# A change to a kernel

A Trainium2 kernel in raw Bass. Each change is traced through the code before it is run; then its result is given, and at the end why.

## The inputs

From the reference program:

~~~python
kernel_name = 'mk_seq_preln_d1_jaxref_r4_d07f15'
_drawn_inputs = setup_inputs
def setup_inputs(seed: int=0):
    np.random.seed(seed)
    _w = jnp.asarray
    def _L0_attn_setup():
        import jax, jax.numpy as jnp
        import numpy as np
        D_MODEL = 256
        NUM_HEADS = 16
        D_HEAD = 64
        N_CTX = 512
        BATCH = 2
        SEQ = 512
        NEG = 10000000000.0
        key = jax.random.key(seed)
        kx, kk, kq, kv, ko = jax.random.split(key, 5)
        s = 1.0 / np.sqrt(D_MODEL)
        x = jax.random.normal(kx, (BATCH, SEQ, D_MODEL), dtype=jnp.float32)
        W_K = jax.random.normal(kk, (NUM_HEADS, D_HEAD, D_MODEL), dtype=jnp.float32) * s
        W_Q = jax.random.normal(kq, (NUM_HEADS, D_HEAD, D_MODEL), dtype=jnp.float32) * s
        W_V = jax.random.normal(kv, (NUM_HEADS, D_HEAD, D_MODEL), dtype=jnp.float32) * s
        W_O = jax.random.normal(ko, (D_MODEL, D_HEAD * NUM_HEADS), dtype=jnp.float32) * s
        return {'x': x, 'W_K': W_K, 'W_Q': W_Q, 'W_V': W_V, 'W_O': W_O}
    _L0_attn_in = _L0_attn_setup()
    def _L0_ffn_setup():
        import jax, jax.numpy as jnp
        import numpy as np
        NUM_EXPERTS = 8
        TOP_K = 2
        D_MODEL = 256
        EXPERT_CAP = 128
        B, S = (4, 512)
        key = jax.random.key(seed)
        ks = jax.random.split(key, 4)
        scale = 1.0 / np.sqrt(D_MODEL)
        x = jax.random.normal(ks[0], (B, S, D_MODEL), dtype=jnp.float32)
        gate_w = jax.random.normal(ks[1], (D_MODEL, NUM_EXPERTS), dtype=jnp.float32) * scale
        w1 = jax.random.normal(ks[2], (NUM_EXPERTS, D_MODEL, EXPERT_CAP), dtype=jnp.float32) * scale
        b1 = jnp.zeros((NUM_EXPERTS, EXPERT_CAP), dtype=jnp.float32)
        w2 = jax.random.normal(ks[3], (NUM_EXPERTS, EXPERT_CAP, D_MODEL), dtype=jnp.float32) * (1.0 / np.sqrt(EXPERT_CAP))
        b2 = jnp.zeros((NUM_EXPERTS, D_MODEL), dtype=jnp.float32)
        return {'x': x, 'gate_w': gate_w, 'w1': w1, 'b1': b1, 'w2': w2, 'b2': b2}
    _L0_ffn_in = _L0_ffn_setup()
    _d = {'L0_attn_x': _L0_attn_in['x'], 'L0_attn_W_K': _L0_attn_in['W_K'], 'L0_attn_W_Q': _L0_attn_in['W_Q'], 'L0_attn_W_V': _L0_attn_in['W_V'], 'L0_attn_W_O': _L0_attn_in['W_O'], 'L0_ffn_gate_w': _L0_ffn_in['gate_w'], 'L0_ffn_w1': _L0_ffn_in['w1'], 'L0_ffn_b1': _L0_ffn_in['b1'], 'L0_ffn_w2': _L0_ffn_in['w2'], 'L0_ffn_b2': _L0_ffn_in['b2']}
    _x0 = _d['L0_attn_x']
    _d['L0_attn_x'] = jax.random.normal(jax.random.fold_in(jax.random.key(seed), 1), (8, 512, 256), dtype=_x0.dtype)
    del _x0
    return _d
def setup_inputs(seed=0):
    import zlib
    import numpy as np
    out = dict(_drawn_inputs(seed))
    spreads = {'L0_ffn_b1': (0.0, 0.1), 'L0_ffn_b2': (0.0, 0.1)}
    factors = {}
    for name, (base, spread) in spreads.items():
        noise = np.random.default_rng([zlib.crc32(name.encode()), seed]).standard_normal(out[name].shape)
        drawn = base * np.exp(spread * noise) if base else spread * noise
        out[name] = jnp.asarray(drawn.astype(out[name].dtype))
    for name, factor in factors.items():
        out[name] = (out[name] * factor).astype(out[name].dtype)
    return out
~~~

## The kernel

This version passes the check below. Parts that the changes do not touch are left out, as marked.

~~~python
from contextlib import ExitStack
import concourse.bass as bass
from concourse import mybir
ALU = mybir.AluOpType
ACT = mybir.ActivationFunctionType
AX = mybir.AxisListType
F32 = mybir.dt.float32
F32R = mybir.dt.float32r
P = 128
BANK = 512
NEG = 10000000000.0
EPS = 1e-5
# ... lines 13 to 16 left out
def wait(eng, sem, b, per_batch, k):
    if isinstance(b, int):
        if b * per_batch + k > 0:
            eng.wait_ge(sem, b * per_batch + k)
    else:
        eng.wait_ge(sem, b * per_batch + k)
def wait_alone(eng, sem, b, per_batch, k, passed):
    wait(eng, sem, b, per_batch, k)
    if not isinstance(b, int):
        eng.sem_inc(passed, 1)
def build_layer(nc, x, wq_t, wk_t, wv_t, wo_t, gate_w, w1, b1_t, w2, b2, out):
    NB, SEQ, D = x.shape
    F = wq_t.shape[1]
    NE, _, CAP = w1.shape
    DH = 64
    NH = F // DH
    NPAIR = NH // 2
    NT = SEQ // P
    NC = D // P
    NG = F // P
    HALF = NPAIR // 2
    SCALE = DH ** -0.5
    SW = P * NT * (NT + 1) // 2
    WSZ = NC * F
    assert SEQ == BANK and CAP == P and NC * F == NG * D == NE * NC * CAP == NE * D
    assert NT == 4 and NPAIR == 8 and NC == 2 and NB % 2 == 0 and NE == 8
    S_AT = [P * t * (t + 1) // 2 for t in range(NT)]
    PT_AT = {0: 0, 1: 512, 3: 896, 2: 1024}
    PT_UNITS = [((0,), 512), ((1, 3), 512), ((2,), 256)]
    SC_UNITS = [((3,), (0,)), ((2,), (0,)), ((1, 0), (0, 256))]
# ... lines 47 to 52 stand in the diff
    with ExitStack() as ctx:
        def sb(name, shape, dt=F32):
            return ctx.enter_context(nc.sbuf_tensor(name, shape, dt))
        def bank(name):
            return ctx.enter_context(nc.psum_tensor(name, [P, BANK], F32))
        def sem(name):
            return ctx.enter_context(nc.semaphore(name))
        x_sb = sb("x_sb", [P, NB * NT * D])
        w_split = sb("w_split", [P, 4 * 2 * WSZ], F32R)
        xnT = sb("xnT", [P, 2, 2, NC, SEQ], F32R)
        xn = sb("xn", [P, NT, D])
        k_dup = sb("k_dup", [P, 2, 2, 2, SEQ], F32R)
        q_stk = sb("q_stk", [P, 2, 2, SEQ], F32R)
        v_sb = sb("v_sb", [P, NT, F])
        s_sb = sb("s_sb", [P, 2, SW])
        pt_sb = sb("pt_sb", [P, 2, 2, SW])
        zT = sb("zT", [P, 2, HALF, SEQ], F32R)
        mask = sb("mask", [P, SEQ])
        ident = sb("ident", [P, P])
# ... lines 72 to 81 left out
        gate_raw = sb("gate_raw", [P, NC, 32])
        gates_w = sb("gates_w", [P, 2, NC, 32], F32R)
# ... lines 84 to 91 left out
        before = sb("before", [P, NE, NE])
# ... lines 93 to 98 left out
        def w_part(i, part):
            return w_split[:, (2 * i + part) * WSZ:(2 * i + part + 1) * WSZ]
        wk, wq, wv = ([w_part(i, r).rearrange("p (c f) -> p c f", c=NC) for r in range(2)] for i in range(3))
        wo = [w_part(3, r).rearrange("p (g d) -> p g d", g=NG) for r in range(2)]
        w1s = [w_part(0, r).rearrange("p (e c h) -> p e c h", e=NE, c=NC) for r in range(2)]
        w2s = [w_part(1, r).rearrange("p (e d) -> p e d", e=NE) for r in range(2)]
        b2s = [w_part(2, 0)[:, r * D:(r + 1) * D] for r in range(2)]
        selT = [w_part(2, 0)[:, 2 * D + r * SEQ:2 * D + (r + 1) * SEQ] for r in range(2)]
        w1_raw = v_sb[:, :, 0:SEQ]
        spare = xn[:, :, :].rearrange("p t d -> p (t d)")
# ... lines 109 to 111 left out
        logitT = spare[0:32, 0:SEQ]
        b2_raw = spare[:, 768:768 + D]
        h_sb = [s_sb[:, r, 0:SEQ] for r in range(2)]
        h_sel = [pt_sb[:, 1, r, 0:SEQ] for r in range(2)]
        h_hi = [k_dup[:, 0, r, 0, :] for r in range(2)]
        h_lo = [k_dup[:, 0, r, 1, :] for r in range(2)]
        kq_bank = bank("kq_bank")
        aux_bank = bank("aux_bank")
        sc_bank = [bank(f"sc_bank{i}") for i in range(3)]
        pt_bank = [bank(f"pt_bank{i}") for i in range(2)]
        z_bank = bank("z_bank")
        up_bank = [kq_bank, pt_bank[0]]
        mask_bank = [pt_bank[1], z_bank]
        y_bank = sc_bank[0:2]
        route_bank = sc_bank[2]
        d_x0 = sem("d_x0")
        d_x1 = sem("d_x1")
        d_x = sem("d_x")
        d_w = [sem(f"d_attn_w{i}") for i in range(4)]
        d_small = sem("d_small")
        d_w1, d_w2, d_b2 = sem("d_w1"), sem("d_w2"), sem("d_b2")
        d_dup = sem("d_dup")
# ... lines 134 to 139 stand in the diff
        xn_ready = sem("xn_ready")
        aux_ready, aux_free = sem("aux_ready"), sem("aux_free")
        xn_hi = sem("xn_hi")
        xn_lo = sem("xn_lo")
        kq_ready = sem("kq_ready")
        kq_hi, kq_lo = sem("kq_hi"), sem("kq_lo")
        v_ready = sem("v_ready")
        sc_ready = sem("sc_ready")
        sc_masked = sem("sc_masked")
        exp_done = sem("exp_done")
        inv_done = sem("inv_done")
        p_ready = sem("p_ready")
        pt_ready = sem("pt_ready")
        pt_copied = sem("pt_copied")
        z_ready = sem("z_ready")
# ... lines 155 to 189 left out
        LOGITS_AT, LOGIT_BACK_AT, SELT_AT = 3, 3, 7
        GATES_AT, SELECT_AT = 5, 6
        ROUTE = 12
        ROUTE_HEAD, ROUTE_GATES, ROUTE_COMPARE, ROUTE_SELECT = 2, 5, 6, 10
        def wait_z_used(eng, b, p):
            if p >= 0:
                wait(eng, aux_ready, b, AUX, aux_k(b, (K_O1 if p < HALF else K_O0)[1]) + 1)
            elif isinstance(b, int):
                wait(eng, aux_ready, b - 1, AUX, aux_k(b - 1, K_O0[1]) + 1)
            else:
                wait(eng, aux_ready, b, AUX, aux_k(b, K_O0[1]) + 1 - AUX)
        block = ctx.enter_context(nc.Block())
        def batches(eng, body):
            with eng.Fori(1, NB - 2, 2) as i:
                body(i, 1)
# ... lines 205 to 225 stand in the diff
                sp.dma_start(x_tiles(b, 0, NT).rearrange("p (t d) -> p t d", t=NT),
                             x[b].rearrange("(t p) d -> p t d", p=P)).then_inc(d_x, 16)
            sp.dma_start(b1_sb[:, :], b1_t).then_inc(d_small, 16)
            sp.wait_ge(const_set, 7)
            sp.dma_start(gate_raw[:, :, 0:NE], gate_w.rearrange("(c p) e -> p c e", p=P)).then_inc(d_small, 16)
            def duplicate(b, per, k, buf):
                wait_alone(sp, kq_lo, b, 2 * per, 2 * k + 1, passed)
                wait(sp, d_dup, b, 32 * per, 32 * k)
                for head, (src, dst) in enumerate(((0, 64), (64, 0))):
                    sp.dma_start(k_dup[dst:dst + 64, buf, head, :, :].bitcast(F32),
                                 k_dup[src:src + 64, buf, head, :, :].bitcast(F32)).then_inc(d_dup, 16)
            def batch(b, first_pair=1, last_pair=NPAIR):
                for p in range(first_pair, last_pair + 1):
                    duplicate(b, NPAIR, p, p % 2)
            duplicate(0, 0, 0, 0)
            batch(0)
            batches(sp, lambda b, q: batch(b))
            batch(NB - 1, last_pair=NPAIR - 2)
            sp.wait_ge(z_ready, NPAIR * (NB - 1) + HALF)
            for a in range(NT):
                sp.dma_start(w1_raw[:, a, :].rearrange("p (e c h) -> p e c h", e=2, c=NC),
                             w1[2 * a:2 * a + 2].rearrange("e (c p) h -> p e c h", p=P)).then_inc(d_w1, 16)
            sp.wait_ge(zero_set, 1)
            for t in range(NT):
                sp.dma_start(b2_raw[32 * t:32 * t + NE, :], b2).then_inc(d_b2, 16)
            batch(NB - 1, NPAIR - 1, NPAIR - 1)
            sp.wait_ge(moe_w_lo, 1)
            for a in range(NT):
                sp.dma_start(w1_raw[:, a, :].rearrange("p (e d) -> p e d", e=2),
                             w2[2 * a:2 * a + 2].rearrange("e p d -> p e d")).then_inc(d_w2, 16)
            with sp.Fori(0, NB) as m:
                sp.wait_ge(res_ready, 2 * m + 2)
                sp.dma_start(out[span(m, 1)].rearrange("b (t p) d -> p (b t) d", p=P),
                             x_tiles(m, 0, NT).rearrange("p (t d) -> p t d", t=NT)).then_inc(d_out, 16)
            sp.wait_ge(d_out, 16 * NB)
        @block.gpsimd
        def _(pool):
            pool.memset(minus_half[:, :], -0.5).then_inc(const_set, 1)
            pool.memset(euler[:, :], EULER).then_inc(const_set, 1)
            pool.memset(ident[:, :], 0.0).then_inc(const_set, 1)
# ... lines 266 to 270 left out
            pool.affine_select(out=ident[:, :], in_=ident[:, :], compare_op=ALU.not_equal, fill=1.0,
                               base=0, pattern=[[-1, P]], channel_multiplier=1).then_inc(const_set, 1)
            pool.affine_select(out=mask[:, SEQ - P:SEQ], in_=mask[:, SEQ - P:SEQ], compare_op=ALU.is_ge,
# ... lines 274 to 284 left out
                pool.tensor_scalar(var_moe[:, :], mv_moe[:, :, 1], EPS, None, ALU.add)\
                    .then_inc(moe_pool_step, 1)
                wait(pool, moe_pool_step, c, 2, 2 * k + 1)
                pool.tensor_tensor(rstd_moe[:, span(b * NT, NT)], var_moe[:, :], minus_half[:, :], ALU.pow)\
                    .then_inc(moe_pool_step, 1)
                wait(pool, moe_pool_step, c, 2, 2 * k + 2)
                wait(pool, mean_moe_ready, c, 1, k + 1)
                pool.tensor_tensor(shift_moe[:, span(b * NT, NT)], mean_moe[:, :], rstd_moe[:, span(b * NT, NT)],
                                   ALU.mult).then_inc(rstd_moe_ready, 1)
            def route_exp_part(m, k):
                wait(pool, route_step, m, ROUTE, ROUTE * k + ROUTE_HEAD)
                pool.tensor_tensor(gate[:, :, :].rearrange("p t e -> p (t e)"), euler[:, :],
                                   logit[:, :, :].rearrange("p t e -> p (t e)"), ALU.pow).then_inc(route_exp, 1)
            def batch(b, q):
# ... lines 299 to 304 stand in the diff
            pool.memset(b2_raw, 0.0).then_inc(zero_set, 1)
            rsqrt_moe(NB - 1, -1)
            route_exp_part(0, 0)
            for count, src, hi, lo in ((2, w1_raw, w_part(1, 0).rearrange("p (a n) -> p a n", a=NT),
                                        w_part(1, 1).rearrange("p (a n) -> p a n", a=NT)),
                                       (3, b2_raw, b2s[0], b2s[1])):
                pool.wait_ge(moe_w_hi, count)
                pool.tensor_tensor(lo, src, hi.bitcast(F32), ALU.subtract).then_inc(moe_w_lo, 1)
            rsqrt_moe(NB, -1)
            route_exp_part(0, 1)
            batches(pool, lambda m, q: route_exp_part(m, 1))
        @block.scalar
        def _(act):
# ... lines 318 to 329 stand in the diff
                wait(act, d_dup, b, 32 * NPAIR, 32 * (p - 1))
                for head in range(2):
                    r = slice(64 * head, 64 * head + 64)
                    last = act.activation(k_dup[r, buf, head, 0, :], kq_bank[r, :], ACT.Copy)
                last.then_inc(kq_hi, 1)
            def q_hi(b, p, buf):
                wait(act, kq_ready, b, 2 * NPAIR, 2 * p + 2)
                for head in range(2):
                    r = slice(64 * head, 64 * head + 64)
                    last = act.activation(q_stk[r, buf, head, :], kq_bank[r, :], ACT.Copy)
                last.then_inc(kq_hi, 1)
            def exps(b, h, order):
                for t in order:
                    wait(act, sc_masked, b, 4 * NH, 4 * h + NT - t)
                    s = s_sb[:, h % 2, S_AT[t]:S_AT[t] + P * (t + 1)]
                    act.activation(s, s, ACT.Exp, bias=neg_max[:, h % 2, t:t + 1], scale=-1.0,
                                   accum_out=row_sum[:, h % 2, t:t + 1]).then_inc(exp_done, 1)
            def pt_copy(b, h, unit):
# ... lines 348 to 354 left out
                act.activation(pt_sb[:, pair % 2, h % 2, at:at + width], pt_bank[n % 2][:, 0:width], ACT.Copy)\
                   .then_inc(pt_copied, 1)
            def z_part(b, p):
                wait(act, z_ready, b, NPAIR, p + 1)
                wait_z_used(act, b, p)
                act.activation(zT[:, 0, p % HALF, :], z_bank[:, :], ACT.Copy).then_inc(z_hi, 1)
            def normalise_moe(c, k, aux, ka, tiles=range(NT)):
                wait(act, norm_step, c, 1, k + 1)
                wait(act, aux_ready, *aux, ka)
                for t in tiles:
                    last = act.activation(xn[:, t, :], x_tiles(c + k, t, 1), ACT.Identity,
                                          bias=shift_now[:, t:t + 1], scale=rstd_now[:, t:t + 1])
                if NT - 1 in tiles:
                    last.then_inc(xn_ready, 1)
            def batch(b, q, first=False, last=False):
                for p in range(NPAIR):
                    for ab in range(2):
                        h = 2 * p + ab
                        slot = (p, ab)
                        if ab == 0 and not (first and p < 2):
                            z_part(b, p - 2)
                        if not (last and p == NPAIR - 1):
# ... lines 377 to 383 stand in the diff
                            if slot == after(XNT_SLOTS[u]):
                                xnt_hi(b, AUX, aux_k(b, K_XNT[u]), u, 1 - q)
                        if last and slot == after(LOGIT_SLOT):
                            logitT_copy(0, 0, aux_bank)
# ... lines 388 to 393 stand in the diff
                            exps(b, h, (3,))
                        exps(b, h, (2,))
                        if has_prev:
                            pt_copy(b, h - 1, 1)
# ... lines 398 to 403 stand in the diff
                            prepare_experts(slot)
            def prepare_experts(slot):
                if slot == GATES_SLOT:
                    weight_hi(2, gate_raw[:, :, :], gates_w[:, 0], d_small, 32, gates_hi)
                    for t in range(NT):
                        r = slice(32 * t, 32 * t + 32)
                        last = act.activation(pick[r, :], ident[r, 32 * t:32 * t + NE], ACT.Copy)
                    last.then_inc(pick_ready, 1)
                if slot == W1_SLOT:
                    weight_hi(0, w1_raw, w_part(0, 0).rearrange("p (a n) -> p a n", a=NT), d_w1, 16 * NT, moe_w_hi)
                    for buf in range(2):
                        act.activation(selT[buf].rearrange("p (a n) -> p a n", a=2),
                                       mask[:, 0:SEQ // 2].unsqueeze(1).broadcast_to([P, 2, SEQ // 2]), ACT.Copy)
                if slot == W2_SLOT:
                    weight_hi(1, w1_raw, w_part(1, 0).rearrange("p (a n) -> p a n", a=NT), d_w2, 16 * NT, moe_w_hi)
                    weight_hi(2, b2_raw, b2s[0], d_b2, 16 * NT, moe_w_hi)
# ... lines 420 to 437 stand in the diff
            z_part(NB, -2)
            for unit in range(3):
                pt_copy(NB, -1, unit)
            z_part(NB, -1)
            def selT_copy(m, k, q):
                wait(act, route_ready, m, 3, 3 * k + 3)
                for t in range(NT):
                    act.activation(selT[q][32 * t:32 * t + 32, t * P:(t + 1) * P],
                                   route_bank[32 * t:32 * t + 32, 0:P], ACT.Copy).then_inc(selT_ready, 1)
            def experts(m, q, last=False):
                for e in range(NE):
                    wait(act, up_ready, m, NE, e + 1)
                    wait(act, h_sel_ready, m, NE, e - 1)
                    act.activation(h_sb[e % 2], up_bank[e % 2][:, :], ACT.Gelu, bias=b1_sb[:, e:e + 1])\
# ... lines 452 to 456 left out
                    act.activation(h_hi[e % 2], h_sel[e % 2], ACT.Copy).then_inc(h_hi_ready, 1)
                    if not last and e == 0:
                        normalise_moe(m, 1, (m, 2), aux_moe, (2, 3))
                    if not last and e in XNT_EXPERTS:
                        u = XNT_EXPERTS.index(e)
                        xnt_hi(m, 2, aux_moe + u, u, 1 - q)
# ... lines 463 to 471 left out
        def _(dve):
            def weight_lo(src, hi, dst, ready, count, done):
                dve.wait_ge(ready, count)
                dve.tensor_tensor(dst, src, hi.bitcast(F32), ALU.subtract).then_inc(done, 1)
# ... lines 476 to 483 left out
            def stats_moe(c, k):
                b = c + k
                if isinstance(b, int):
# ... lines 487 to 494 left out
                wait(dve, ln_moe_step, c, 2, 2 * k + 2)
                dve.tensor_scalar(mean_moe[:, :], mv_moe[:, :, 0], -1.0, None, ALU.mult)\
                   .then_inc(mean_moe_ready, 1)
            def norm_factors(c, k):
                b = c + k
                wait(dve, rstd_moe_ready, c, 1, k + 1)
                wait(dve, xn_ready, c, 1, NB + k)
                dve.tensor_scalar(shift_now[:, :], shift_moe[:, span(b * NT, NT)], 1.0, None, ALU.mult)
                dve.tensor_scalar(rstd_now[:, :], rstd_moe[:, span(b * NT, NT)], 1.0, None, ALU.mult)\
                   .then_inc(norm_step, 1)
            def normalise(c, k, b, aux, ka):
                wait(dve, rstd_ready, c, 1, k + 1)
                wait(dve, aux_ready, *aux, ka)
                for t in range(NT):
# ... lines 509 to 517 stand in the diff
                for head in range(2):
                    r = slice(64 * head, 64 * head + 64)
                    last = dve.tensor_tensor(k_dup[r, buf, head, 1, :], kq_bank[r, :],
                                             k_dup[r, buf, head, 0, :].bitcast(F32), ALU.subtract)
                last.then_inc(kq_lo, 1)
            def q_lo(b, p, buf):
                wait(dve, kq_hi, b, 2 * NPAIR, 2 * p + 2)
                for head in range(2):
                    r = slice(64 * head, 64 * head + 64)
                    o = slice(64 - 64 * head, 128 - 64 * head)
                    last = dve.tensor_tensor(q_stk[o, buf, head, :], kq_bank[r, :],
                                             q_stk[r, buf, head, :].bitcast(F32), ALU.subtract)
                last.then_inc(kq_lo, 1)
            def mask_and_max(b, h):
                wait(dve, pt_ready, b, 3 * NH, 3 * (h - 1))
                for unit, (tiles, cols) in enumerate(SC_UNITS):
                    wait_alone(dve, sc_ready, b, 3 * NH, 3 * h + unit + 1, passed)
                    for t, at in zip(tiles, cols):
                        n = P * (t + 1)
                        dve.tensor_tensor_reduce(
                            out=s_sb[:, h % 2, S_AT[t]:S_AT[t] + n], in0=sc_bank[unit][:, at:at + n],
                            in1=mask[:, SEQ - n:SEQ], scale=-SCALE, scalar=FLT_MAX, op0=ALU.add, op1=ALU.min,
                            accum_out=neg_max[:, h % 2, t:t + 1]).then_inc(sc_masked, 1)
            def divide(b, h):
                for i, (lo_t, hi_t) in enumerate(((2, 4), (0, 2))):
# ... lines 543 to 545 left out
                    for t in (hi_t - 1, lo_t):
                        s = s_sb[:, h % 2, S_AT[t]:S_AT[t] + P * (t + 1)]
                        last = dve.tensor_scalar(s, s, row_inv[:, h % 2, t:t + 1], None, ALU.mult)
                    last.then_inc(p_ready, 1)
            def z_part(b, p):
                wait(dve, z_hi, b, NPAIR, p + 1)
                dve.tensor_tensor(zT[:, 1, p % HALF, :], z_bank[:, :], zT[:, 0, p % HALF, :].bitcast(F32),
                                  ALU.subtract).then_inc(z_lo, 1)
            def add_output(b, k, b_x, u):
                wait(dve, aux_ready, b, AUX, aux_k(b, k) + 1)
                dve.tensor_tensor(x_tiles(b_x, 2 * u, 2), x_tiles(b_x, 2 * u, 2), aux_bank[:, :], ALU.add)\
                   .then_inc(aux_free, 1)
            def linker(m, k, first):
                step = [first]
# ... lines 560 to 564 left out
            def route_head(m, k, bank):
                link, step = linker(m, k, 0)
                lg = bank[:, 0:P].rearrange("p (t e) -> p t e", t=NT)[:, :, 0:NE]
# ... lines 568 to 570 left out
                ins = dve.tensor_tensor(logit[:, :, :], lg, lmax[:, :].unsqueeze(2).broadcast_to(tile_bc), ALU.subtract)
# ... lines 572 to 600 left out
            def batch(b, q, first=False, last=False):
                for p in range(NPAIR):
                    for ab in range(2):
                        h = 2 * p + ab
                        slot = (p, ab)
                        for slots, ks, b_x in ((O1_SLOTS, K_O1, b - 1), (O0_SLOTS, K_O0, b)):
                            for u in range(2):
                                if slot == after(slots[u]) and not (first and slots == O1_SLOTS):
                                    add_output(b, ks[u], b_x, u)
                        if ab == 0 and not (first and p < 2):
                            z_part(b, p - 2)
                        mask_and_max(b, h)
                        for u in range(NC):
                            if slot == after(XNT_SLOTS[u]):
                                xnt_lo(b, 1, u, 1 - q)
# ... lines 616 to 618 left out
                        if slot == STATS_SLOT and not last:
                            if first:
                                dve.wait_ge(d_x1, 16)
                            stats(b, 1, b + 1)
                        if slot == NORM_SLOT and not last:
                            normalise(b, 1, b + 1, (b, AUX), aux_k(0, K_XNT[1]) + 1 - AUX)
                            if first:
# ... lines 626 to 628 left out
                        if slot == MOE_STATS_SLOT and not first:
                            stats_moe(b, -1)
                        if last:
                            prepare_experts(slot)
            def prepare_experts(slot):
                if slot == GATES_SLOT:
                    weight_lo(gate_raw[:, :, :], gates_w[:, 0], gates_w[:, 1], gates_hi, 1, gates_lo)
                if slot == W1_SLOT:
                    weight_lo(w1_raw, w_part(0, 0).rearrange("p (a n) -> p a n", a=NT),
                              w_part(0, 1).rearrange("p (a n) -> p a n", a=NT), moe_w_hi, 1, moe_w_lo)
                if slot == after(LOGIT_BACK_SLOT):
                    route_head(0, 0, aux_bank)
                if slot == SELECT_SLOT:
                    gates(0, 0)
                    compare(0, 0)
                    select(0, 0, 0)
# ... lines 645 to 661 stand in the diff
            batch(NB - 1, 1, last=True)
            z_part(NB, -2)
            z_part(NB, -1)
            for u in range(2):
                dve.wait_ge(aux_ready, aux_o1_last + u + 1)
                dve.tensor_tensor(x_tiles(NB - 1, 2 * u, 2), x_tiles(NB - 1, 2 * u, 2), aux_bank[:, :], ALU.add)\
                   .then_inc(aux_free, 1)
            def result(m, q, k=0, tiles=range(NT)):
                wait(dve, y_ready, m, NE, NE * (k + 1))
                for t in tiles:
                    last = dve.scalar_tensor_tensor(
                        x_tiles(m + k, t, 1), y_bank[t // 2][:, (t % 2) * D:(t % 2) * D + D],
                        tok_w[:, q, t:t + 1], x_tiles(m + k, t, 1), ALU.mult, ALU.add)
                    if t % 2 == 1:
                        last.then_inc(res_ready, 1)
            def experts(m, q, first=False, last=False):
                if not last:
                    norm_factors(m, 1)
                for e in range(NE):
                    if not last and e == XNT_EXPERTS[0] + 1:
                        xnt_lo(m, NB + 1, 0, 1 - q)
                    if not last and e == XNT_EXPERTS[1] + 1:
                        xnt_lo(m, NB + 1, 1, 1 - q)
# ... lines 685 to 691 left out
                    if not first and e == 0:
                        result(m, 1 - q, -1, (0, 1))
                    if first and e == 1:
                        dve.wait_ge(aux_free, aux_moe)
# ... lines 696 to 699 left out
                    dve.tensor_tensor(h_lo[e % 2], h_sel[e % 2], h_hi[e % 2].bitcast(F32), ALU.subtract)\
                       .then_inc(h_lo_ready, 1)
                    if not first and e == 0:
# ... lines 703 to 707 left out
            experts(0, 0, first=True)
            batches(dve, lambda m, q: experts(m, q))
            experts(NB - 1, 1, last=True)
            result(NB - 1, 1)
        @block.tensor
        def _(pe):
            def split_product(out_ap, pairs):
                terms = [(s[i], v[j]) for s, v in pairs for i, j in ((0, 0), (0, 1), (1, 0))]
                for n, (s, v) in enumerate(terms):
                    last = pe.matmul(out_ap, s, v, start=(n == 0), stop=(n == len(terms) - 1))
                return last
            def k_or_q(b, p, w, unit, buf, cols):
                wait(pe, kq_lo, b, 2 * NPAIR, 2 * p + unit)
                split_product(kq_bank[:, :],
                              [([w[r][:, c, cols * P:(cols + 1) * P] for r in range(2)],
# ... lines 723 to 737 stand in the diff
                    last = split_product(aux_bank[:, (t % 2) * D:(t % 2) * D + D],
                                         [([zT[:, r, g, t * P:(t + 1) * P] for r in range(2)],
                                           [wo[r][:, half * HALF + g, :] for r in range(2)]) for g in range(HALF)])
                last.then_inc(aux_ready, 1)
            def scores(b, h):
                p, head = h // 2, h % 2
                if head == 0:
                    wait(pe, kq_lo, b, 2 * NPAIR, 2 * p + 2)
                    wait(pe, d_dup, b, 32 * NPAIR, 32 * (p + 1))
                for unit, (tiles, cols) in enumerate(SC_UNITS):
                    wait(pe, sc_masked, b, 4 * NH, 4 * (h - 1) + (1, 2, 4)[unit])
                    for t, at in zip(tiles, cols):
                        n = P * (t + 1)
                        for part in range(2):
                            last = pe.matmul(sc_bank[unit][:, at:at + n],
                                             q_stk[:, p % 2, head, t * P:(t + 1) * P],
                                             k_dup[:, p % 2, head, part, 0:n], start=(part == 0), stop=(part == 1))
                    last.then_inc(sc_ready, 1)
            def transposes(b, h, units):
                wait(pe, p_ready, b, 2 * NH, 2 * (h + 1))
                for unit in units:
                    n = 3 * h + unit
                    wait(pe, pt_copied, b, 3 * NH, n - 1)
                    at = 0
                    for j in PT_UNITS[unit][0]:
                        for t in range(j, NT):
                            col = S_AT[t] + j * P
                            last = pe.transpose(pt_bank[n % 2][:, at:at + P], s_sb[:, h % 2, col:col + P], ident[:, :])
                            at += P
                    last.then_inc(pt_ready, 1)
            def head_outputs(b, p, keys):
                wait(pe, pt_copied, b, 3 * NH, 6 * p + 4 if keys[0] == 0 else 6 * p + 6)
# ... lines 770 to 776 stand in the diff
                    for head in range(2):
                        n = SEQ - j * P
                        f = (2 * p + head) % NH * DH
                        last = pe.matmul(z_bank[64 * head:64 * head + 64, j * P:SEQ], v_sb[:, j, f:f + DH],
                                         pt_sb[:, p % 2, head, PT_AT[j]:PT_AT[j] + n],
                                         start=(j == 0), stop=(j == NT - 1))
                if keys[-1] == NT - 1:
                    last.then_inc(z_ready, 1)
            def logitT_unit(m, k, buf, bank):
                split_product(bank[0:32, :], [([gates_w[:, r, c, :] for r in range(2)],
                                               [xnT[:, buf, r, c, :] for r in range(2)])
                                              for c in range(NC)]).then_inc(route_ready, 1)
            def logit_unit(m, k, bank):
                wait_alone(pe, logitT_ready, m, 1, k + 1, passed)
                for t in range(NT):
                    last = pe.transpose(bank[:, 32 * t:32 * t + 32], logitT[:, t * P:(t + 1) * P], ident[0:32, 0:32])
                last.then_inc(route_ready, 1)
            def selT_unit(m, k):
                wait(pe, route_step, m, ROUTE, ROUTE * k + ROUTE_SELECT)
                pe.transpose(route_bank[:, 0:P], sel_pad[:, :, :].rearrange("p t e -> p (t e)"), ident[:, :])\
                  .then_inc(route_ready, 1)
            def up(m, e, q):
                wait(pe, h_ready, m, NE, e - 1)
                split_product(up_bank[e % 2][:, :],
                              [([w1s[r][:, e, c, :] for r in range(2)],
                                [xnT[:, q, r, c, :] for r in range(2)]) for c in range(NC)]).then_inc(up_ready, 1)
# ... lines 803 to 822 left out
            def experts(m, q, first=False, last=False):
                for e in range(NE):
                    if not (first and e == 0):
                        up(m, e, q)
                    mask_unit(m, e, q)
                    if not last and e == LOGITS_AT:
                        wait(pe, aux_free, m, 2, aux_moe + 2)
                        logitT_unit(m, 1, 1 - q, route_bank)
                    if not (first and e == 0):
                        down(m, e - 1, q if e > 0 else 1 - q)
                    if not last and e == SELT_AT:
                        selT_unit(m, 1)
                    if not last and e == LOGIT_BACK_AT:
                        logit_unit(m, 1, route_bank)
                    if not last and e in XNT_EXPERTS:
                        u = XNT_EXPERTS.index(e)
                        wait(pe, xn_ready, m, 1, NB + 2)
                        wait(pe, aux_free, m, 2, aux_moe + u)
                        xnt_unit(u)
            def batch(b, q, first=False, last=False):
                for p in range(NPAIR):
                    for ab in range(2):
# ... lines 845 to 857 stand in the diff
                            transposes(b, h - 1, (2,))
                        if ab == 0 and not (first and p == 0):
                            head_outputs(b, p - 1, (0,))
                        for u in range(NC):
                            if slot == XNT_SLOTS[u]:
                                wait(pe, xn_ready, b, 1, 2)
                                wait_aux(b, K_XNT[u])
                                xnt_unit(u)
                        if last and slot == LOGIT_SLOT:
                            pe.wait_ge(gates_lo, 1)
                            wait_aux(b, K_V0[0])
                            logitT_unit(0, 0, 0, aux_bank)
                        if last and slot == O0_SLOTS[0]:
                            pe.wait_ge(logitT_ready, 1)
# ... lines 872 to 877 stand in the diff
                        if last and slot == LOGIT_BACK_SLOT:
                            pe.wait_ge(aux_free, aux_o1_last)
                            logit_unit(0, 0, aux_bank)
                        pair = p + 1 + ab
                        if not (last and pair >= NPAIR):
                            k_or_q(b, pair, (wq, wk)[ab], 1 - ab, q if pair < NPAIR else 1 - q, pair % NPAIR)
# ... lines 884 to 903 stand in the diff
            pe.wait_ge(moe_w_lo, 1)
            up(0, 0, 0)
            transposes(NB, -1, (0, 1, 2))
            head_outputs(NB, -1, (0,))
            head_outputs(NB, -1, (1, 2, 3))
            pe.wait_ge(sc_masked, 4 * NH * NB)
            pe.wait_ge(pt_copied, 3 * NH * NB)
            pe.wait_ge(moe_w_lo, 3)
            pe.wait_ge(pick_ready, 1)
            selT_unit(0, 0)
            for u in range(2):
                pe.wait_ge(z_lo, NPAIR * NB)
                pe.wait_ge(aux_free, aux_o1_last + u)
                output_unit(u, 1)
            experts(0, 0, first=True)
# ... lines 919 to 921 left out
def kernel(L0_attn_x, L0_attn_W_K, L0_attn_W_Q, L0_attn_W_V, L0_attn_W_O, L0_ffn_gate_w,
# ... lines 923 to 929 left out
    arrays = {
        "x": np.ascontiguousarray(L0_attn_x),
        "wq_t": rows(L0_attn_W_Q),
        "wk_t": rows(L0_attn_W_K),
        "wv_t": rows(L0_attn_W_V),
# ... lines 935 to 948 left out
~~~

## The check

Each version is built for the chip and then run in the instruction-level simulator with its race detector on. The run must end, and the outputs must be finite and agree with the reference within bounds. A version can fail by a data race, a semaphore race, a deadlock, NaN or inf, wrong values, a read of memory that it has not written, or a refusal by the build. The simulator fills memory that was never written with NaN and refuses most reads of bytes that still belong to an earlier tile.

## Change 1, to the kernel above

~~~diff
--- before.py
+++ after.py
@@ -47,6 +47,8 @@
     AUX = 14
     K_V1, K_O1, K_XNT, K_V0, K_O0 = (0, 3, 4, 5), (1, 2), (6, 7), (8, 11, 12, 13), (9, 10)
     def aux_k(b, k):
+        if isinstance(b, int) and b == 0 and 0 <= k < 4:
+            return 6 + (k == 3)
         return 4 + k - (1 if isinstance(b, int) and b == NB - 1 and k > 8 else 0)
     aux_o1_last = AUX * (NB - 1) + aux_k(NB - 1, K_O0[1]) + 1
     aux_moe = aux_o1_last + 2
@@ -134,6 +136,7 @@
         d_out = sem("d_out")
         const_set = sem("const_set")
         w_hi, w_lo = sem("w_hi"), sem("w_lo")
+        vo_lo = sem("vo_lo")
         ln_step = sem("ln_step")
         rstd_ready = sem("rstd_ready")
         pool_step = sem("pool_step")
@@ -205,21 +208,20 @@
                 body(i + 1, 0)
         def x_tiles(b, t, n):
             return x_sb[:, span(b * (NT * D) + t * D, n * D)]
-        w_raw = [pt_sb[:, i % 2, :, 0:WSZ // 2] for i in range(2)]
+        w_raw = [buf[:, :, 0:WSZ // 2] for buf in (pt_sb[:, 0], pt_sb[:, 1], s_sb, pt_sb[:, 1])]
+        start_bank = [aux_bank, z_bank]
         @block.sync
         def _(sp):
             sp.dma_start(x_tiles(0, 0, NT).rearrange("p (t d) -> p t d", t=NT),
                          x[0].rearrange("(t p) d -> p t d", p=P)).then_inc(d_x0, 16)
+            weights = [w.rearrange("(c p) f -> p c f", p=P) for w in (wk_t, wq_t, wv_t)]
+            for i in range(3):
+                sp.dma_start(w_raw[i], weights[i]).then_inc(d_w[i], 16)
             sp.dma_start(x_tiles(1, 0, NT).rearrange("p (t d) -> p t d", t=NT),
                          x[1].rearrange("(t p) d -> p t d", p=P)).then_inc(d_x1, 16)
-            weights = [w.rearrange("(c p) f -> p c f", p=P) for w in (wk_t, wq_t, wv_t)]
-            for i in range(3):
-                if i >= 2:
-                    sp.wait_ge(w_lo, i - 1)
-                sp.dma_start(w_raw[i % 2], weights[i]).then_inc(d_w[i], 16)
             sp.wait_ge(w_lo, 2)
             for c in range(2):
-                sp.dma_start(w_raw[1][:, c, :].rearrange("p (g d) -> p g d", g=NG // 2),
+                sp.dma_start(w_raw[3][:, c, :].rearrange("p (g d) -> p g d", g=NG // 2),
                              wo_t[c * (F // 2):(c + 1) * (F // 2), :].rearrange("(g p) d -> p g d", p=P))\
                   .then_inc(d_w[3], 16)
             for b in range(2, NB):
@@ -299,6 +301,11 @@
                 rsqrt(b, 1)
                 rsqrt_moe(b, -1)
             rsqrt(0, 0)
+            for i in (2, 3):
+                pool.wait_ge(w_hi, i + 1)
+                pool.tensor_tensor(w_part(i, 1).rearrange("p (c f) -> p c f", c=2), w_raw[i],
+                                   w_part(i, 0).rearrange("p (c f) -> p c f", c=2).bitcast(F32), ALU.subtract)\
+                    .then_inc(vo_lo, 1)
             rsqrt(0, 1)
             batches(pool, batch)
             pool.wait_ge(aux_ready, AUX * (NB - 1) + aux_k(NB - 1, K_XNT[1]) + 1)
@@ -318,12 +325,19 @@
             def weight_hi(i, src, dst, landed, count, done):
                 act.wait_ge(landed, count)
                 act.activation(dst, src, ACT.Copy).then_inc(done, 1)
-            def xnt_hi(b, per, k, u, buf):
+            def attention_weight_hi(i, count=16):
+                weight_hi(i, w_raw[i], w_part(i, 0).rearrange("p (c f) -> p c f", c=2), d_w[i], count, w_hi)
+            def xnt_hi(b, per, k, u, buf, bank=aux_bank):
                 wait(act, aux_ready, b, per, k + 1)
-                act.activation(xnT[:, buf, 0, u, :], aux_bank[:, :], ACT.Copy).then_inc(xn_hi, 1)
+                act.activation(xnT[:, buf, 0, u, :], bank[:, :], ACT.Copy).then_inc(xn_hi, 1)
             def v_unit(b, k, half, t):
                 wait(act, aux_ready, b, AUX, aux_k(b, k) + 1)
-                act.activation(v_sb[:, t, half * SEQ:(half + 1) * SEQ], aux_bank[:, :], ACT.Copy)\
+                v_copy(half, t, aux_bank)
+            def first_v_unit(t):
+                act.wait_ge(aux_ready, NC + t + 1)
+                v_copy(0, t, start_bank[t % 2])
+            def v_copy(half, t, bank):
+                act.activation(v_sb[:, t, half * SEQ:(half + 1) * SEQ], bank[:, :], ACT.Copy)\
                    .then_inc(aux_free, 1)
             def k_hi(b, p, buf):
                 wait(act, kq_ready, b, 2 * NPAIR, 2 * p + 1)
@@ -377,7 +391,7 @@
                             (k_hi if ab == 0 else q_hi)(b, p + 1, (p + 1) % 2)
                         for half, slots, ks in ((1, V1_SLOTS, K_V1), (0, V0_SLOTS, K_V0)):
                             for t in range(NT):
-                                skip = (last and half == 0) or (first and half == 1 and t < 2)
+                                skip = last and half == 0
                                 if slot == after(slots[t]) and not skip:
                                     v_unit(b, ks[t], half, t)
                         for u in range(NC):
@@ -388,6 +402,8 @@
                         has_prev = not (first and h == 0)
                         if ab == 1:
                             exps(b, h, (3,))
+                        if first and h == 3:
+                            act.wait_ge(vo_lo, 2)
                         if has_prev:
                             pt_copy(b, h - 1, 0)
                         if ab == 0:
@@ -398,6 +414,10 @@
                         exps(b, h, (1, 0))
                         if has_prev:
                             pt_copy(b, h - 1, 2)
+                        if first and h == 0:
+                            for t in (2, 3):
+                                first_v_unit(t)
+                            attention_weight_hi(3, 32)
                         if last and slot == NORM_SLOT:
                             normalise_moe(0, 0, (b, AUX), aux_k(0, K_XNT[1]) + 1 - AUX)
                         if last:
@@ -420,18 +440,15 @@
             def logitT_copy(m, k, bank):
                 wait(act, route_ready, m, 3, 3 * k + 1)
                 act.activation(logitT, bank[0:32, :], ACT.Copy).then_inc(logitT_ready, 1)
-            for i in range(2):
-                weight_hi(i, w_raw[i % 2], w_part(i, 0).rearrange("p (c f) -> p c f", c=2), d_w[i], 16, w_hi)
+            attention_weight_hi(0)
             for u in range(NC):
-                xnt_hi(0, 0, u, u, 0)
-            weight_hi(2, w_raw[0], w_part(2, 0).rearrange("p (c f) -> p c f", c=2), d_w[2], 16, w_hi)
+                xnt_hi(0, 0, u, u, 0, start_bank[u])
+            attention_weight_hi(1)
+            attention_weight_hi(2)
             k_hi(0, 0, 0)
             q_hi(0, 0, 0)
-            weight_hi(3, w_raw[1], w_part(3, 0).rearrange("p (c f) -> p c f", c=2), d_w[3], 32, w_hi)
-            for t in range(NT):
-                v_unit(0, t - 2, 0, t)
             for t in range(2):
-                v_unit(0, 2 + t, 1, t)
+                first_v_unit(t)
             batch(0, 0, first=True)
             batches(act, lambda b, q: batch(b, q))
             batch(NB - 1, 1, last=True)
@@ -509,9 +526,9 @@
                     last = dve.tensor_scalar(xn[:, t, :], x_tiles(b, t, 1), bn_mv[:, t, 0:1],
                                              rstd[:, t:t + 1], ALU.subtract, ALU.mult)
                 last.then_inc(xn_ready, 1)
-            def xnt_lo(c, k, u, buf):
+            def xnt_lo(c, k, u, buf, bank=aux_bank):
                 wait(dve, xn_hi, c, 2, 2 * k + u + 1)
-                dve.tensor_tensor(xnT[:, buf, 1, u, :], aux_bank[:, :], xnT[:, buf, 0, u, :].bitcast(F32),
+                dve.tensor_tensor(xnT[:, buf, 1, u, :], bank[:, :], xnT[:, buf, 0, u, :].bitcast(F32),
                                   ALU.subtract).then_inc(aux_free, 1)
             def k_lo(b, p, buf):
                 wait(dve, kq_hi, b, 2 * NPAIR, 2 * p + 1)
@@ -645,17 +662,14 @@
             dve.wait_ge(d_x0, 16)
             stats(0, 0, 0)
             normalise(0, 0, 0, (0, 0), 0)
+            for u in range(NC):
+                xnt_lo(0, 0, u, 0, start_bank[u])
             for i in range(2):
                 weight_lo(w_raw[i], w_part(i, 0).rearrange("p (c f) -> p c f", c=2),
                           w_part(i, 1).rearrange("p (c f) -> p c f", c=2), w_hi, i + 1, w_lo)
-            for u in range(NC):
-                xnt_lo(0, 0, u, 0)
-            weight_lo(w_raw[0], w_part(2, 0).rearrange("p (c f) -> p c f", c=2),
-                      w_part(2, 1).rearrange("p (c f) -> p c f", c=2), w_hi, 3, w_lo)
             k_lo(0, 0, 0)
             q_lo(0, 0, 0)
-            weight_lo(w_raw[1], w_part(3, 0).rearrange("p (c f) -> p c f", c=2),
-                      w_part(3, 1).rearrange("p (c f) -> p c f", c=2), w_hi, 4, w_lo)
+            dve.wait_ge(vo_lo, 1)
             dve.wait_ge(const_set, 10)
             batch(0, 0, first=True)
             batches(dve, lambda b, q: batch(b, q))
@@ -723,15 +737,17 @@
                                 [xnT[:, buf, r, c, :] for r in range(2)]) for c in range(NC)]).then_inc(kq_ready, 1)
             def v_unit(b, k, half, t, buf):
                 wait_aux(b, k)
-                split_product(aux_bank[:, :],
+                v_product(half, t, buf, aux_bank)
+            def v_product(half, t, buf, bank):
+                split_product(bank[:, :],
                               [([xnT[:, buf, r, c, t * P:(t + 1) * P] for r in range(2)],
                                 [wv[r][:, c, half * SEQ:(half + 1) * SEQ] for r in range(2)]) for c in range(NC)])\
                     .then_inc(aux_ready, 1)
             def wait_aux(b, k):
                 wait(pe, aux_free, b, AUX, aux_k(b, k))
-            def xnt_unit(u):
+            def xnt_unit(u, bank=aux_bank):
                 for t in range(NT):
-                    last = pe.transpose(aux_bank[:, t * P:(t + 1) * P], xn[:, t, u * P:(u + 1) * P], ident[:, :])
+                    last = pe.transpose(bank[:, t * P:(t + 1) * P], xn[:, t, u * P:(u + 1) * P], ident[:, :])
                 last.then_inc(aux_ready, 1)
             def output_unit(u, half):
                 for t in (2 * u, 2 * u + 1):
@@ -770,7 +786,7 @@
                 if keys[0] == 0:
                     wait(pe, z_lo, b, NPAIR, p)
                     if p == 0:
-                        wait(pe, aux_free, b, AUX, 8 if isinstance(b, int) and b == 0 else 4)
+                        wait(pe, aux_free, b, AUX, 6 if isinstance(b, int) and b == 0 else 4)
                     if p == HALF:
                         wait_aux(b, K_V1[3] + 1)
                 for j in keys:
@@ -845,13 +861,17 @@
                         h = 2 * p + ab
                         slot = (p, ab)
                         scores(b, h)
+                        if first and h == 0:
+                            for t in (2, 3):
+                                pe.wait_ge(aux_free, t + 1)
+                                v_product(0, t, 0, start_bank[t % 2])
                         if not (first and h == 0):
                             transposes(b, h - 1, (0, 1))
                         if ab == 1 and not (first and p == 0):
                             head_outputs(b, p - 1, (1, 2, 3))
                         for half, slots, ks in ((1, V1_SLOTS, K_V1), (0, V0_SLOTS, K_V0)):
                             for t in range(NT):
-                                skip = (last and half == 0) or (first and half == 1 and t < 2)
+                                skip = last and half == 0
                                 if slot == slots[t] and not skip:
                                     v_unit(b, ks[t], half, t, 1 - q if half == 0 else q)
                         if not (first and h == 0):
@@ -872,6 +892,8 @@
                         for half, slots, ks in ((1, O1_SLOTS, K_O1), (0, O0_SLOTS, K_O0)):
                             for u in range(2):
                                 if slot == slots[u] and not (first and half == 1):
+                                    if first and u == 0:
+                                        pe.wait_ge(vo_lo, 2)
                                     wait(pe, z_lo, b, NPAIR, HALF * (1 - half))
                                     wait_aux(b, ks[u])
                                     output_unit(u, half)
@@ -884,20 +906,16 @@
             pe.wait_ge(const_set, 8)
             pe.wait_ge(xn_ready, 1)
             for u in range(NC):
-                wait(pe, aux_free, 0, 0, u)
-                xnt_unit(u)
+                xnt_unit(u, start_bank[u])
             pe.wait_ge(aux_free, NC)
             pe.wait_ge(w_lo, 1)
             k_or_q(0, 0, wk, 0, 0, 0)
             pe.wait_ge(w_lo, 2)
             k_or_q(0, 0, wq, 1, 0, 0)
+            pe.wait_ge(vo_lo, 1)
+            for t in range(2):
+                v_product(0, t, 0, start_bank[t])
             k_or_q(0, 1, wk, 0, 0, 1)
-            pe.wait_ge(w_lo, 3)
-            for t in range(NT):
-                v_unit(0, t - 2, 0, t, 0)
-            for t in range(2):
-                v_unit(0, 2 + t, 1, t, 0)
-            pe.wait_ge(w_lo, 4)
             batch(0, 0, first=True)
             batches(pe, lambda b, q: batch(b, q))
             batch(NB - 1, 1, last=True)
~~~

### Trace

1. Hunks in order.
   - `aux_k` gets a batch-0 branch for k 0..3.
   - New semaphore `vo_lo`.
   - `w_raw` becomes four views (pt_sb 0, pt_sb 1, s_sb, pt_sb 1), and `start_bank` = aux_bank, z_bank.
   - SP issues wk, wq and wv with no wait, then x[1], then wo after `w_lo` 2.
   - Pool computes the low parts of wv and wo.
   - ACT: helper functions, `first_v_unit`, no V1 skip for t<2, a `vo_lo` 2 wait at h=3, tiles 2 and 3 plus wo-high at the end of h=0, and a new prologue order.
   - DVE: `xnt_lo` takes a bank and moves before the weight lows; the wv and wo lows go; a `vo_lo` 1 wait is added.
   - PE: `v_product`, `xnt_unit(bank)`, the p=0 z wait goes from 8 to 6, tiles 2 and 3 move into h=0, a `vo_lo` 2 wait precedes O0, and a new prologue.

2. Do the aux counts still line up? PE increments `aux_ready` for two transposes (1, 2), V tiles 0 and 1 (3, 4), and tiles 2 and 3 (5, 6). Batch 0 then issues V1[0] with k=0: `aux_k`=6, wait_aux 6, ready 7. V1[1] has k=3: 7, ready 8. O1 is skipped. V1[2] has k=4: 8 by the old formula. The last, k=13, is 17, giving 18 increments; batch 1's k=0 is 14+4=18. The middle batches use a register b, so the new branch never applies, and in the last batch b is not 0. The old negative k callers, `t - 2`, are removed. The counts agree.

3. Which remaining caller hits the branch with another meaning? `wait_z_used(eng, 0, p)` with p<4 uses `K_O1[1]`=2: 6+1=7, the same number as before. Count 7 now comes from V1[0] inside the batch instead of the prologue. The first such wait is ACT's `z_part(b, p - 2)` at slot (2,0). The slot values are in lines left out. In ordinary batches this same wait is for k=2, which follows k=0 in the sequence, so V1[0] is issued no later than the unit already required there. V1[0] itself needs only `aux_free` 6. No cycle is visible.

4. Start banks. PE writes `xnt_unit(0)` to aux_bank and `xnt_unit(1)` to z_bank with no free wait; these are the first writes of each. ACT copies after `aux_ready` 1 and 2; DVE subtracts after `xn_hi` 1 and 2. PE then does `pe.wait_ge(aux_free, NC)`, so both readers have left both banks before `v_product(0)`. Tile 2 goes to aux_bank after `aux_free` 3 (two xnt_lo plus tile 0's copy), and tile 3 to z_bank after 4. The DVE increments are complete before PE can produce tile 0, so ACT's increments cannot be mistaken for them. ACT's waits are NC+t+1 = 3, 4, 5, 6, matching the production order.

5. z_bank's next writer is `head_outputs(0, 0, (0,))` at slot (1,0), with `aux_free` 6. That means tile 3's copy is done, and all four half-0 tiles of v_sb are written. V1 half 1 is needed from pair 4; `wait_aux(b, K_V1[3] + 1)` gives `aux_k(0,6)`=10: two transposes, four first tiles and four V1 tiles. The reduction from 8 to 6 is therefore sound.

6. Raw-weight buffers. Each view is [128, 2, 1024]; s_sb rows are 2×1280, so 1024 fits. wk, wq and wv land in three distinct regions that nothing has used. wo reuses pt_sb[:,1] after `sp.wait_ge(w_lo, 2)`: DVE's subtraction of wq is complete, and it waited for `w_hi` 2, so ACT's read of that region is also over. `d_w[3]` is waited at the full 32 for its two DMAs, as the Trainium skill's DMA page requires of completion counts.

7. Who first overwrites those regions? s_sb: DVE's `mask_and_max(0,0)`, behind `dve.wait_ge(vo_lo, 1)`; Pool's wv read has ended, and it had waited for `w_hi` 3, so ACT's read has too. pt_sb[:,0]: ACT's `pt_copy(0,0,...)` during h=1 waits for PE transposes, and PE passed `w_lo` 1 before. pt_sb[:,1]: its first copy is head 2, made in iteration h=3. The new `act.wait_ge(vo_lo, 2)` stands before `pt_copy(b, h - 1, 0)` there, so Pool's wo read is finished.

8. Removed `w_lo` 3 and 4 waits. V products now have `pe.wait_ge(vo_lo, 1)`, which covers wv's low part and, through Pool's `w_hi` 3 wait, its high part. O0 in batch 0 has `vo_lo` 2 at u=0. O1 in batch 0 is skipped, and later uses come after that point on PE. Pool is the sole incrementer of `vo_lo`, in order i=2, 3. `w_hi` is incremented by ACT in order 0, 1, 2, 3.

9. Is Pool's subtraction legal? All operands are in SBUF, with outputs shaped p c f of c=2, f=1024. The same engine already writes `w_part(1, 1)` with a bitcast high operand in the MoE part. No PSUM operand appears.

10. Can the prologue deadlock? ACT: wk high, xnt_hi 0 and 1, wq high, wv high, k_hi, q_hi, tiles 0 and 1. DVE: normalise, xnt_lo 0 and 1, wk and wq lows, k_lo, q_lo, `vo_lo` 1. PE: transposes, `aux_free` 2, K after `w_lo` 1, Q after `w_lo` 2, `vo_lo` 1, V 0 and 1, then K of pair 1. wv high itself waits only for its DMA and stands before k_hi and q_hi on ACT, so Pool reaches `vo_lo` 1 independently of K and Q. PE's pair-1 K needs `kq_lo` 2, which DVE posts before its wait. Everything advances.

11. Pool sits at `w_hi` 4 before `rsqrt(0, 1)`. ACT posts that at the end of h=0, after tiles 2 and 3 and exps of head 0. Those need PE's scores and tile products in h=0 and DVE's masks of h=0. PE waits there for `aux_free` 3 and 4, posted before ACT's batch. If V1[0] sat at (0,0), PE would wait for 6, and ACT's h=0 copies would still provide it, their inputs having been issued earlier on PE. The DVE `normalise` of batch 1 needs rsqrt(0,1); NORM_SLOT is not printed, and only a slot in h=0 ahead of the masks could matter, while that code stands after `mask_and_max`. The ring does not close.

12. xn reuse: for batch 0, `normalise` waits for `aux_k(0,7)+1-14` = -2, that is, nothing. DVE has already run both `xnt_lo`, behind `xn_hi` 2, behind `aux_ready` 2, so the first transposes have read xn. SP moving x[1] later is covered by `dve.wait_ge(d_x1, 16)`.

13. No fault was found. The riskiest new access is the reuse of z_bank for V tile 3 followed by the head output, closed by the p=0 wait of `aux_free` 6; next is wo raw in pt_sb[:,1], closed by the `vo_lo` 2 wait at h=3. The unseen slot tables leave a small doubt about ordering. The forecast is a pass.

Verdict before the run: it passes the check (chance of passing: 88 in 100).

### Result

The version passed the check.

## Why change 1 passed

A near version deadlocked:

~~~text
DeadlockException: Deadlock detected!
simulate(): machine quiescent with 40 timeline(s) still parked — deadlock:
  core 0 I-2969: parked on SemWait { wait: SyncWait { sync_type: semaphore, id: 126, ant_name: Some("kq_hi"), wait_mode: sem_ge_imm, wait_value: Some(4), wait_reg: None }, receive_overhead_ns: 7 }
  core 0 I-356: parked on SemWait { wait: SyncWait { sync_type: semaphore, id: 114, ant_name: Some("w_hi"), wait_mode: sem_ge_imm, wait_value: Some(4), wait_reg: None }, receive_overhead_ns: 35 }
[cut]
~~~

From that version to this one:

~~~diff
--- before.py
+++ after.py
@@ -331,6 +331,11 @@
                 wait(act, aux_ready, b, per, k + 1)
                 act.activation(xnT[:, buf, 0, u, :], bank[:, :], ACT.Copy).then_inc(xn_hi, 1)
-            def v_unit(b, k, half, t, bank=aux_bank):
+            def v_unit(b, k, half, t):
                 wait(act, aux_ready, b, AUX, aux_k(b, k) + 1)
+                v_copy(half, t, aux_bank)
+            def first_v_unit(t):
+                act.wait_ge(aux_ready, NC + t + 1)
+                v_copy(0, t, start_bank[t % 2])
+            def v_copy(half, t, bank):
                 act.activation(v_sb[:, t, half * SEQ:(half + 1) * SEQ], bank[:, :], ACT.Copy)\
                    .then_inc(aux_free, 1)
@@ -412,5 +417,5 @@
                         if first and h == 0:
                             for t in (2, 3):
-                                v_unit(0, t - 2, 0, t, start_bank[t % 2])
+                                first_v_unit(t)
                             attention_weight_hi(3, 32)
                         if last and slot == NORM_SLOT:
@@ -444,5 +449,5 @@
             q_hi(0, 0, 0)
             for t in range(2):
-                v_unit(0, t - 2, 0, t, start_bank[t])
+                first_v_unit(t)
             batch(0, 0, first=True)
             batches(act, lambda b, q: batch(b, q))
~~~

The place most likely to break is ACT's wait for V tiles 2 and 3 in iteration h=0. PE's counts there are fixed: two transposes give `aux_ready` 1 and 2, and the four first tiles give 3, 4, 5 and 6. `act.wait_ge(aux_ready, NC + t + 1)` asks for exactly these.

The near version called `v_unit(0, t - 2, 0, t, start_bank[t % 2])`, which waits for `aux_k(b, k) + 1`. For t=0 and 1, k is -2 and -1, the new branch does not apply, and the waits are 3 and 4, which is right. For t=2 and 3, k is 0 and 1, the branch returns 6, and both waits become 7. Increment 7 is V1[0], which PE issues only after `aux_free` 6. The last two of those six are the copies that ACT is holding back, so the ring closes.

The message fits. `w_hi` 4 is likely Pool's wo wait, since `attention_weight_hi(3, 32)` stands after the stuck copies. `kq_hi` 4 is likely DVE's `q_lo` for pair 1, whose ACT half comes in h=1. ACT's own park is not among the printed lines.

The deciding rule comes from the code: a wait must ask for a count that its producer can reach without anything that the waiter posts only after that wait.

On a chip. No chip run of this version is shown, and a pass in the simulator leaves that open.

The trace in hindsight. Step 4 decided it: "ACT's waits are NC+t+1 = 3, 4, 5, 6" recounts correctly against PE's increments. Step 11 closed the other half, that ACT's h=0 copies supply the `aux_free` 6 that V1[0] needs. Step 2 noted that the `t - 2` callers were removed but did not work out that, under the new branch, two of them would have waited for 7. Steps 3 and 11 rested on slot tables that are left out, and step 7 partly on the unprinted wait in `pt_copy`; the pass settles those doubts for the simulator only.

To carry over. When an index-to-count helper gains a special case, evaluate every caller that passes a shifted index such as `t - 2`, and check that each resulting wait value is reached before the producer needs something that the waiter posts only after that wait.
